# A change to a kernel

A Trainium2 kernel in raw Bass. Each change is traced through the code before it is run; then its result is given, and at the end why.

## The inputs

The reference program's inputs, by name, type and shape:

~~~text
L0_attn_x: float32 [2, 1024, 512]
L0_attn_w_qkv: float32 [3072, 512]
L0_attn_w_o: float32 [512, 2048]
L0_attn_qn_g: float32 [128]
L0_attn_qn_b: float32 [128]
L0_attn_kn_g: float32 [128]
L0_attn_kn_b: float32 [128]
L0_ffn_wq_gate: int32 [1408, 512]
L0_ffn_s_gate: float32 [1408]
L0_ffn_wq_up: int32 [1408, 512]
L0_ffn_s_up: float32 [1408]
L0_ffn_wq_down: int32 [512, 1408]
L0_ffn_s_down: float32 [512]
~~~

## The kernel

This version passes the check below. Parts that the changes do not touch are left out, as marked.

~~~python
from contextlib import ExitStack
import concourse.bass as bass
from concourse import mybir
F32 = mybir.dt.float32
F32R = mybir.dt.float32r
BF16 = mybir.dt.bfloat16
I32 = mybir.dt.int32
ALU = mybir.AluOpType
ACT = mybir.ActivationFunctionType
AX_X = mybir.AxisListType.X
P = 128
B, S, DIM = 2, 1024, 512
H, HKV, D = 16, 4, 128
REP = H // HKV
HID = 1408
EPS = 1e-5
ZERO_POINT = 128.0
KC = DIM // P
NC = HID // P
TILES = B * S // P
TG = 4
TPG = TILES // TG
GTOK = TPG * P
QKV_TILES = (H + 2 * HKV)
NST = S // P
KV_COLS = (REP + 2) * D
QK_COLS = (REP + 1) * D
def ffn_events():
    first = [[] for _ in range(NC)]
    for c in range(NC - 1):
        first[c] = [("g", c + 1), ("u", c + 1), ("d", c + 1)]
# ... lines 32 to 46 left out
def ffn_block(nc, dram, scratch):
# ... lines 48 to 50 left out
    FIRST, MIDDLE, LAST = ffn_events()
    prologue = [("x", t) for t in range(TPG)] + [("g", 0), ("u", 0), ("d", 0)]
    def slots(tg):
        return FIRST if isinstance(tg, int) and tg == 0 else LAST if isinstance(tg, int) and tg == TG - 1 else MIDDLE
    def flat(by_slot):
        return [e for slot in by_slot for e in slot]
    lists = {"pro": prologue, "first": flat(FIRST), "middle": flat(MIDDLE), "last": flat(LAST)}
    def count(events, kinds):
        return sum(e[0] in kinds for e in events)
    def before(tg, kinds):
        if isinstance(tg, int) and tg == 0:
            return count(prologue, kinds)
        return count(prologue, kinds) + count(lists["first"], kinds) + (tg - 1) * count(lists["middle"], kinds)
    RAW = "gudqo"
    STAGED = "qo"
    PRE = "gudx"
    RAW_RING, STAGE_RING, X_RING, H_RING, GU_RING = 2, 2, 2, 2, 3
    ctx = ExitStack()
    with ctx:
        def sb(name, shape, dt=F32):
            return ctx.enter_context(nc.sbuf_tensor(name, shape, dt))
        def sem(name):
            return ctx.enter_context(nc.semaphore(name))
# ... lines 74 to 86 left out
        stats = sb("stats", [P, X_RING, 6])
# ... lines 88 to 93 left out
        prep = ctx.enter_context(nc.psum_tensor("prep", [P, DIM], F32))
        gu = ctx.enter_context(nc.psum_tensor("gu", [P, GU_RING, GTOK], F32))
        y = ctx.enter_context(nc.psum_tensor("y", [P, TPG, DIM], F32))
# ... lines 97 to 121 left out
        def walk(tg):
            seen = []
            for c, events in enumerate(slots(tg)):
                for n, e in enumerate(events):
                    yield c, n, e, list(seen)
                    seen.append(e)
        def prologue_walk():
            for n, e in enumerate(prologue):
                yield 0, n, e, prologue[:n]
        def index(tg, seen, kinds="gudqox"):
            if tg is None:
                return count(seen, kinds)
            return before(tg, kinds) + count(seen, kinds)
        def ring(tg, seen, kinds, n):
            return count(seen, kinds) % n
        def uses(events, kinds, n, slot):
            return len(range(slot, count(events, kinds), n))
        def ring_uses(tg, seen, kinds, n, slot):
            within = uses(seen, kinds, n, slot)
            if tg is None:
                return within
            pro = uses(prologue, kinds, n, slot)
            if isinstance(tg, int) and tg == 0:
                return pro + within
            return (pro + uses(lists["first"], kinds, n, slot) + within
                    + (tg - 1) * uses(lists["middle"], kinds, n, slot))
# ... lines 148 to 163 left out
        def all_walks(engine, body):
            body(None)
            body(0)
            with engine.Fori(1, TG - 1) as tg:
                body(tg)
            body(TG - 1)
        block = ctx.enter_context(nc.Block())
        @block.gpsimd
        def _(pool):
# ... lines 173 to 178 left out
            def rstd_of(n, slot):
                pool.wait_ge(moments_done, n + 1)
                pool.tensor_tensor(veps[:, slot, :], moments[:, slot, 1:2], eps_col[:, :], ALU.add).then_inc(veps_done, 1)
                pool.wait_ge(veps_done, n + 1)
                pool.tensor_tensor(rstd[:, slot, :], veps[:, slot, :], minus_half[:, :], ALU.pow).then_inc(rstd_done, 1)
            def low_of_h(n, s):
                pool.wait_ge(hhi_done, n + 1)
                pool.tensor_tensor(hT[:, s, 1, :], hf[:, s, :], hT[:, s, 0, :], ALU.subtract).then_inc(hlo_done, 1)
            def body(tg):
                events = prologue_walk() if tg is None else walk(tg)
                todo = {}
                for c, n, e, seen in events:
                    todo.setdefault(c, []).append((e, seen))
                for c in range(1 if tg is None else NC):
                    for e, seen in todo.get(c, []):
                        if e[0] == "x":
                            rstd_of(index(tg, seen, "x"), ring(tg, seen, "x", X_RING))
                    if tg is not None:
                        low_of_h(tg * NC + c, c % H_RING)
# ... lines 198 to 224 left out
            def store(tg, e, seen):
                kind, n = e
                if kind in STAGED:
                    slot = ring(tg, seen, STAGED, STAGE_RING)
                    done = 0 if isinstance(tg, int) and tg == 0 else before(tg, kind)
                    out = (wqkvT_out if kind == "q" else woT_out)[done + n]
                    sp.wait_ge(lo_done, index(tg, seen) + 1)
                    sp.dma_start(out, stage[:, slot].bitcast(F32)).then_inc(stage_out[slot], 16)
                if kind == "x" and n == TPG - 1:
                    group = 0 if tg is None else tg + 1
                    sp.wait_ge(lo_done, index(tg, seen) + 1)
                    sp.dma_start(xT_out[group], xT[:, group % 2].bitcast(F32)).then_inc(xT_stored, 16)
            def store_gate(tg, t):
                sp.wait_ge(g_done, tg * TPG + t + 1)
                sp.dma_start(gate_out[tg * TPG + t], gbuf[:, t % 2, :]).then_inc(g_out[t % 2], 16)
            def body(tg):
                events = [(c, e, seen) for c, _, e, seen in (prologue_walk() if tg is None else walk(tg))]
                for k in range(min(2, len(events))):
                    load(tg, *events[k][1:])
                at = 0
                for c in range(1 if tg is None else NC):
                    while at < len(events) and events[at][0] == c:
                        store(tg, *events[at][1:])
                        if at + 2 < len(events):
                            load(tg, *events[at + 2][1:])
                        at += 1
                    if c == 0 and tg is not None and not (isinstance(tg, int) and tg == 0):
                        for t in range(TPG):
                            store_gate(tg - 1, t)
# ... lines 254 to 264 left out
        def destination(tg, e, seen, part):
            kind, n = e
            if kind == "x":
                parity = 0 if tg is None else (tg + 1) % 2
                return xT[:, parity, n, part]
            if kind in "gu":
                return (wgT if kind == "g" else wuT)[:, part, :, n * P:(n + 1) * P]
            if kind == "d":
                return wdT[:, part, n, :].rearrange("p (c n) -> p c n", c=KC)
            return stage[:, ring(tg, seen, STAGED, STAGE_RING), part]
# ... lines 275 to 295 left out
            def silu(tg, c):
                n = tg * NC + c
                act.wait_ge(gate_done, n + 1)
                if c >= H_RING:
                    act.wait_ge(hlo_done, n - H_RING + 1)
                elif not (isinstance(tg, int) and tg == 0):
                    act.wait_ge(hlo_done, tg * NC)
                act.activation(hf[:, c % H_RING, :], gu[:, (2 * c) % GU_RING, :], ACT.Silu,
                               scale=s_col[:, 0, c:c + 1]).then_inc(silu_done, 1)
            def high_of_h(tg, c):
                n = tg * NC + c
                act.wait_ge(h_done, n + 1)
                if c >= H_RING:
                    act.wait_ge(down_done, n - H_RING + 1)
                elif not (isinstance(tg, int) and tg == 0):
                    act.wait_ge(down_done, tg * NC - (1 - c) if c else tg * NC)
                act.copy(hT[:, c % H_RING, 0, :], hf[:, c % H_RING, :]).then_inc(hhi_done, 1)
            def gates(tg):
                for t in range(TPG):
                    act.wait_ge(yscaled, tg * TPG + t + 1)
                    act.activation(gbuf[:, t % 2, :], gbuf[:, t % 2, :], ACT.Silu).then_inc(g_done, 1)
            def body(tg):
                todo = {}
                for c, n, e, seen in (prologue_walk() if tg is None else walk(tg)):
                    todo.setdefault(c, []).append((e, seen))
                if tg is None:
                    for e, seen in todo[0]:
                        high(tg, e, seen)
                    return
                for c in range(NC):
                    events = todo.get(c, [])
                    for k, step in enumerate((lambda: silu(tg, c), lambda: high_of_h(tg, c), lambda: None, lambda: None)):
                        if k < len(events):
                            high(tg, *events[k])
                        step()
                    if c == 0 and not (isinstance(tg, int) and tg == 0):
                        gates(tg - 1)
# ... lines 333 to 335 left out
        def _(dve):
            def ready(tg, e, seen):
                kind, n = e
                if kind in "gud":
# ... lines 340 to 342 left out
                    dve.tensor_scalar(raw[:, slot, :], raw[:, slot, :].bitcast(I32), -ZERO_POINT, None,
                                      ALU.add).then_inc(pre_done, 1)
                if kind == "x":
                    slot = ring(tg, seen, "x", X_RING)
                    k = index(tg, seen, "x")
                    dve.wait_ge(x_in[slot], 16 * (ring_uses(tg, seen, "x", X_RING, slot) + 1))
                    dve.bn_stats(stats[:, slot, :], xin[:, slot, :]).then_inc(stats_done, 1)
                    dve.wait_ge(stats_done, k + 1)
                    dve.tensor_copy(touched[:, :], stats[:, slot, 0:1])
                    dve.bn_aggr(moments[:, slot, :], stats[:, slot, :]).then_inc(moments_done, 1)
                    dve.wait_ge(rstd_done, k + 1)
                    dve.tensor_scalar(xin[:, slot, :], xin[:, slot, :], moments[:, slot, 0:1], rstd[:, slot, :],
                                      ALU.subtract, ALU.mult).then_inc(pre_done, 1)
            def low(tg, e, seen):
                dve.wait_ge(hi_done, index(tg, seen) + 1)
                dve.tensor_tensor(destination(tg, e, seen, 1), bank, destination(tg, e, seen, 0),
                                  ALU.subtract).then_inc(lo_done, 1)
            def gated(tg, c):
                n = tg * NC + c
                dve.wait_ge(up_done, n + 1)
                dve.wait_ge(silu_done, n + 1)
                dve.scalar_tensor_tensor(hf[:, c % H_RING, :], gu[:, (2 * c + 1) % GU_RING, :], s_col[:, 1, c:c + 1],
                                         hf[:, c % H_RING, :], ALU.mult, ALU.mult).then_inc(h_done, 1)
            def scale_y(tg):
                dve.wait_ge(down_done, (tg + 1) * NC)
                for t in range(TPG):
                    if t >= 2 or not (isinstance(tg, int) and tg == 0):
                        dve.wait_ge(g_out[t % 2], 16 * (tg * (TPG // 2) + t // 2))
                    dve.tensor_tensor(gbuf[:, t % 2, :], y[:, t, :], sd_row[:, :], ALU.mult).then_inc(yscaled, 1)
            def body(tg):
                todo = {}
                events = [(c, e, seen) for c, _, e, seen in (prologue_walk() if tg is None else walk(tg))]
                for c, e, seen in events:
                    todo.setdefault(c, []).append((e, seen))
                following = [(e, seen) for _, e, seen in events][1:]
                if tg is None:
                    ready(tg, *todo[0][0])
                    for e, seen in todo[0]:
                        if following:
                            ready(tg, *following.pop(0))
                        low(tg, e, seen)
                    return
                ready(tg, *events[0][1:])
                for c in range(NC):
                    slot_events = todo.get(c, [])
                    for k in range(4):
                        if k < len(slot_events):
                            if following:
                                ready(tg, *following.pop(0))
                            low(tg, *slot_events[k])
                        if k == 1:
                            gated(tg, c)
                    if c == 0 and not (isinstance(tg, int) and tg == 0):
                        scale_y(tg - 1)
# ... lines 397 to 400 left out
        def _(pe):
            pe.wait_ge(ident_ready, 1)
            def turn(tg, e, seen):
                kind, n = e
                if kind in PRE:
# ... lines 406 to 409 left out
                i = index(tg, seen)
                if not (isinstance(i, int) and i == 0):
                    pe.wait_ge(lo_done, i)
                src = xin[:, ring(tg, seen, "x", X_RING), :] if kind == "x" else raw[:, ring(tg, seen, RAW, RAW_RING), :]
# ... lines 414 to 416 left out
            def hidden(tg, c, side):
                w = (wgT, wuT)[side]
                use = 2 * c + side
                if use >= GU_RING:
                    n = tg * NC + (use - GU_RING) // 2
                    pe.wait_ge(silu_done if (use - GU_RING) % 2 == 0 else h_done, n + 1)
                elif not (isinstance(tg, int) and tg == 0):
                    pe.wait_ge(silu_done, tg * NC)
                    pe.wait_ge(h_done, tg * NC)
# ... lines 426 to 432 left out
            def down(tg, c):
                pe.wait_ge(hlo_done, tg * NC + c + 1)
                if c == 0 and not (isinstance(tg, int) and tg == 0):
                    pe.wait_ge(yscaled, tg * TPG)
                for t in range(TPG):
                    for hp, wp in ((0, 0), (0, 1), (1, 0)):
                        last = pe.matmul(y[:, t, :], hT[:, c % H_RING, hp, t * P:(t + 1) * P], wdT[:, wp, c, :],
                                         start=(c == 0 and hp == wp == 0), stop=(c == NC - 1 and hp == 1))
                last.then_inc(down_done, 1)
            def body(tg):
                todo = {}
                for c, n, e, seen in (prologue_walk() if tg is None else walk(tg)):
                    todo.setdefault(c, []).append((e, seen))
                if tg is None:
                    for e, seen in todo[0]:
                        turn(tg, e, seen)
                    pe.wait_ge(lo_done, len(prologue))
                    return
                for c in range(NC):
                    events = todo.get(c, [])
                    if c == 0:
                        pe.wait_ge(lo_done, before(tg, "gudqox"))
                    elif isinstance(tg, int) and tg == 0:
                        pe.wait_ge(lo_done, before(0, "gudqox") + sum(len(s) for s in FIRST[:c]))
                    steps = [lambda: hidden(tg, c, 0), lambda: hidden(tg, c, 1)]
                    if c > 0:
                        steps.append(lambda: down(tg, c - 1))
                    elif not (isinstance(tg, int) and tg == 0):
                        steps.append(lambda: down(tg - 1, NC - 1))
                    else:
                        steps.append(lambda: None)
                    for k, step in enumerate(steps):
                        if k < len(events):
                            turn(tg, *events[k])
                        step()
                    if len(events) > 3:
                        turn(tg, *events[3])
            all_walks(pe, body)
            down(TG - 1, NC - 1)
QT = 4
UNITS = 2 * REP
HALF = NST // 2
HEAD_RING = 4
LAG = 2
PT_RING = 3
MASKED = -3.0e38
def blocks_of(u):
    return QT * (u // REP + 1)
def blocks_before(u):
    return sum(blocks_of(v) for v in range(u))
BLOCKS = blocks_before(UNITS)
FRONT = ()
STAGES = (("qkv", 0), ("norm", 1), ("affine", 2), ("rope", 4), ("turn", 5))
def token_tiles(tiles, at, gap):
    return [(at + gap * m + late, (kind, n)) for m, n in enumerate(tiles) for kind, late in STAGES]
def opening():
    order = {kind: m for m, kind in enumerate(("turn", "rope", "norm", "affine", "qkv"))}
    placed = sorted(token_tiles(range(HALF), 0, 2), key=lambda p: (p[0], order[p[1][0]]))
    return [step for _, step in placed] + [("spare_k",)] + [("S", 0, t) for t in range(QT)] + [("spare_v",)]
def schedule(another):
    order = {kind: m for m, kind in enumerate(("turn", "rope", "norm", "affine", "qkv"))}
    beside = token_tiles(range(HALF, NST), 0, 2)
    first = blocks_before(REP)
    if another:
        beside += token_tiles(range(HALF), first + 1, 4)
    beside += [(first + late, ("out", t)) for t, late in enumerate((3, 4, 6, 7))]
    blocks = [(u, j) for u in range(UNITS) for j in range(blocks_of(u))]
    steps = []
    for k, (u, j) in enumerate(blocks):
        steps.append(("T", u, j))
        here = sorted((step for at, step in beside if at == k), key=lambda e: order.get(e[0], 9))
        steps += [step for step in here if step[0] in FRONT]
        if another and (u, j) == (UNITS - 1, 0):
            steps.append(("spare_k",))
        if u + 1 < UNITS or another:
            where = (0, 0, 1, 1) if blocks_of(u) == QT else (0, 1, 2, 3)
            steps += [("S", (u + 1) % UNITS, t) for t in range(QT) if where[t] == j]
        steps += [step for step in here if step[0] not in FRONT]
        if k >= LAG:
            steps.append(("PV", *blocks[k - LAG]))
            if another and blocks[k - LAG] == (UNITS - 1, HALF - 1):
                steps.append(("spare_v",))
    steps += [("PV", *e) for e in blocks[-LAG:]]
    steps += [("out", QT + t) for t in range(QT)]
    return steps
def attention_block(nc, dram, scratch, out):
    x, cos, ssin, norms = (dram[k] for k in ("x", "cos", "ssin", "norms"))
    xT_in, wqkvT_in, woT_in, gate_in = scratch
    HEADS = REP + 1
    ctx = ExitStack()
    with ctx:
        def sb(name, shape, dt=F32):
            return ctx.enter_context(nc.sbuf_tensor(name, shape, dt))
        def sem(name):
            return ctx.enter_context(nc.semaphore(name))
        wT = sb("wT", [P, 2, KC, KV_COLS], F32R)
        woT = sb("woT", [P, 2, REP, DIM], F32R)
        xt = sb("xt", [P, 2, 2, KC, P], F32R)
        qk = sb("qk", [P, 2, HEADS, S], F32R)
        v = sb("v", [P, 2, NST, D], F32R)
        k_spare = sb("k_spare", [P, 2, HALF * P], F32R)
        v_spare = sb("v_spare", [P, 2, HALF, D], F32R)
        pbuf = sb("pbuf", [P, 2, sum(QT + t + 1 for t in range(QT)) * P])
        pT = sb("pT", [P, PT_RING, 2, QT * P], F32R)
        aT = sb("aT", [P, 2, REP, QT * P], F32R)
        yacc = sb("yacc", [P, NST, DIM])
        cos_sb = sb("cos_sb", [P, NST, D // 2])
        ssin_sb = sb("ssin_sb", [P, NST, D])
        rows = sb("rows", [P, 2, HEADS, D])
        heads = sb("heads", [P, HEAD_RING, QK_COLS])
        rotated = sb("rotated", [P, QK_COLS])
        xg = sb("xg", [P, 2, 2, DIM])
# ... lines 545 to 547 left out
        zeros = sb("zeros", [P, P])
        stats = sb("stats2", [P, 2, HEADS, 6])
        moments = sb("moments2", [P, 2, HEADS, 2])
        veps = sb("veps2", [P, 2, HEADS])
# ... lines 552 to 560 left out
        mask = pbuf[:, 1, 0:P]
        s_ps = ctx.enter_context(nc.psum_tensor("s_ps", [P, 2, S], F32))
        t_ps = ctx.enter_context(nc.psum_tensor("t_ps", [P, 2, QT * P], F32))
        o_ps = ctx.enter_context(nc.psum_tensor("o_ps", [P, 2, QT * P], F32))
        consts_made = sem("consts_made")
        consts_ready = sem("consts_ready")
        tables_in = sem("tables_in")
        rows_ready = sem("rows_ready")
        w_in = sem("w_in")
        wo_in = sem("wo_in")
        xt_in = [sem(f"xt_in{i}") for i in range(2)]
        qkv_done = sem("qkv_done")
        stats_done = sem("stats_done2")
        moments_done = sem("moments_done2")
        veps_done = sem("veps_done2")
        rstd_done = sem("rstd_done2")
        nbias_done = sem("nbias_done")
        norm_done = sem("norm_done")
        vhi_done = sem("vhi_done")
        vlo_done = sem("vlo_done")
        raw_done = sem("raw_done")
        affine_step = sem("affine_step")
        affine_done = sem("affine_done")
        cosed = sem("cosed")
        rope_done = sem("rope_done")
        turned = sem("turned2")
        qkhi_done = sem("qkhi_done")
        qklo_done = sem("qklo_done")
        khi_moved = sem("khi_moved")
        klo_moved = sem("klo_moved")
        v_free = sem("v_free")
        vhi_moved = sem("vhi_moved")
        vlo_moved = sem("vlo_moved")
        s_done = sem("s_done")
        max_done = sem("max_done")
        exp_done = sem("exp_done")
        linv_done = sem("linv_done")
        p_done = sem("p_done")
        pt_turned = sem("pt_turned")
        pthi_done = sem("pthi_done")
        ptlo_done = sem("ptlo_done")
        pv_done = sem("pv_done")
        ahi_done = sem("ahi_done")
# ... lines 604 to 611 left out
        def every_head(engine, body):
            body(-1, True, False)
            for b in range(B):
                with engine.Fori(b * HKV, (b + 1) * HKV - 1) as it:
                    body(it, True, False)
                body((b + 1) * HKV - 1, b + 1 < B, True)
        def steps_of(it, another):
            steps = opening() if isinstance(it, int) and it < 0 else schedule(another)
            held = [("S", 0, QT - 2), ("S", 0, QT - 1)]
            if isinstance(it, int) and it < 0:
                held = [None, None]
            at = 0
            for step in steps:
                slot = last = None
                if step[0] in ("S", "qkv", "turn"):
                    slot, last = at % 2, (held[at % 2], at < 2)
                    held[at % 2] = step
                    at += 1
                yield step, slot, last
        def tile_count(it, n):
            return HALF + it * NST + (n + HALF) % NST
        def s_count(it, u, t):
            return it * (UNITS * QT) + (u * QT + t if u else UNITS * QT + t)
        def cols(t, u):
            return (QT * (u // REP) + t + 1) * P
        def weights(u, t, c0, c1):
            at = sum(QT + s + 1 for s in range(t)) * P
            return pbuf[:, u % 2, at + c0:at + c1]
        def first_col(u, j):
            r = j - QT * (u // REP)
            return min(max(r, 0), 2) * P
        def out_bank(i):
            return 1 if i < QT else i % 2
        def k_place(n, part):
            if n < HALF:
                return k_spare[:, part, n * P:(n + 1) * P]
            return qk[:, part, REP, n * P:(n + 1) * P]
        def v_place(n, part):
            return v_spare[:, part, n, :] if n < HALF else v[:, part, n, :]
        def results_before(it):
            return (it // HKV) * NST
        block = ctx.enter_context(nc.Block())
        @block.sync
        def _(sp):
            def load_w(kv):
                for s, tile in enumerate([kv * REP + h for h in range(REP)] + [H + kv, H + HKV + kv]):
                    sp.dma_start(wT[:, :, :, s * D:(s + 1) * D].bitcast(F32), wqkvT_in[tile]).then_inc(w_in, 16)
            def load_x(it, b, n):
                k = tile_count(it, n)
                if not (isinstance(k, int) and k < 2):
                    sp.wait_ge(qkv_done, k - 1)
                sp.dma_start(xt[:, n % 2].bitcast(F32), xT_in[b * (TG // B) + n // TPG, :, n % TPG]).then_inc(xt_in[n % 2], 16)
# ... lines 664 to 666 left out
            for part in range(2):
                for dst, src in ((rows[:, part, 0:REP, :], norms[part]), (rows[:, part, REP:HEADS, :], norms[2 + part])):
                    sp.dma_start(dst, src.rearrange("(o a d) -> o a d", o=1, a=1).to_broadcast([P, dst.shape[1], D])).then_inc(tables_in, 16)
            sp.dma_start(cos_sb[:, :, :], cos).then_inc(tables_in, 16)
            sp.dma_start(ssin_sb[:, :, :], ssin).then_inc(tables_in, 16)
            load_x(-1, 0, 2)
            load_x(-1, 0, 3)
            def head(it, b, another, final):
                kv = it - b * HKV
                load_x(it, b, HALF)
                load_x(it, b, HALF + 1)
                sp.wait_ge(out_done, 1 + it * NST)
                for h in range(REP):
                    sp.dma_start(woT[:, :, h, :].bitcast(F32), woT_in[kv * REP + h]).then_inc(wo_in, 16)
                load_x(it, b, HALF + 2)
                load_x(it, b, HALF + 3)
                if final:
                    load_result(it, 0)
                    load_result(it, 1)
                if another:
                    sp.wait_ge(qkv_done, tile_count(it, NST - 1) + 1)
                    load_w(0 if final else kv + 1)
                    for n in range(HALF):
                        load_x(it, b + 1 if final else b, n)
                if final:
                    for i in range(NST):
                        k = results_before(it) + i
                        sp.wait_ge(fin_done, k + 1)
                        sp.dma_start(out[k], xg[:, i % 2, 0, :]).then_inc(stored[i % 2], 16)
                        if i + 2 < NST:
                            load_result(it, i + 2)
            def load_result(it, i):
                k = results_before(it) + i
                if k >= 2:
                    sp.wait_ge(stored[i % 2], 16 * (k // 2))
                sp.dma_start(xg[:, i % 2, 0, :], x[k]).then_inc(xg_in[i % 2], 16)
                sp.dma_start(xg[:, i % 2, 1, :], gate_in[k]).then_inc(xg_in[i % 2], 16)
# ... lines 704 to 707 left out
            for i in range(2):
                sp.wait_ge(stored[i], 16 * (B * NST // 2))
        @block.gpsimd
        def _(pool):
            pool.memset(ident[:, :], 0.0).then_inc(consts_made, 1)
            pool.memset(mask, 0.0).then_inc(consts_made, 1)
            pool.memset(zeros[:, :], 0.0).then_inc(consts_made, 1)
            pool.memset(minus_half[:, :], -0.5).then_inc(consts_made, 1)
            pool.memset(minus_one[:, :], -1.0).then_inc(consts_made, 1)
            pool.memset(eps_col[:, :], EPS).then_inc(consts_made, 1)
            pool.wait_ge(consts_made, 6)
            pool.affine_select(out=ident[:, :], in_=ident[:, :], compare_op=ALU.not_equal, fill=1.0,
                               base=0, pattern=[[-1, P]], channel_multiplier=1).then_inc(consts_made, 1)
            pool.affine_select(out=mask, in_=mask, compare_op=ALU.is_ge, fill=MASKED,
                               base=0, pattern=[[-1, P]], channel_multiplier=1).then_inc(consts_made, 1)
            pool.wait_ge(consts_made, 8)
            pool.tensor_copy(identb[:, :], ident[:, :]).then_inc(consts_ready, 1)
            pool.tensor_copy(maskb[:, :], mask).then_inc(consts_ready, 1)
            pool.memset(yacc[:, :, :], 0.0).then_inc(yzero, 1)
            pool.wait_ge(rows_ready, 2)
            def body(it, another, final):
                for (kind, *a), _, _ in steps_of(it, another):
                    if kind == "qkv":
                        n, = a
                        k = tile_count(it, n)
                        pool.wait_ge(moments_done, k + 1)
                        if not (isinstance(k, int) and k < 2):
                            pool.wait_ge(norm_done, k - 1)
                        pool.tensor_tensor(veps[:, n % 2, :], moments[:, n % 2, :, 1],
                                           eps_col[:, :].to_broadcast([P, HEADS]), ALU.add).then_inc(veps_done, 1)
                        pool.wait_ge(veps_done, k + 1)
                        pool.tensor_tensor(rstd[:, n % 2, :], veps[:, n % 2, :],
                                           minus_half[:, :].to_broadcast([P, HEADS]), ALU.pow).then_inc(rstd_done, 1)
                    if kind == "affine":
                        n, = a
                        k = tile_count(it, n)
                        y = heads[:, n % HEAD_RING, :].rearrange("p (h d) -> p h d", d=D)
                        pool.wait_ge(norm_done, k + 1)
                        pool.tensor_tensor(y, y, rows[:, 0], ALU.mult).then_inc(affine_step, 1)
                        pool.wait_ge(affine_step, 2 * k + 1)
                        pool.tensor_tensor(y, y, rows[:, 1], ALU.add).then_inc(affine_step, 1)
                        pool.wait_ge(affine_step, 2 * k + 2)
                        if not (isinstance(k, int) and k < 1):
                            pool.wait_ge(rope_done, k)
                        y = heads[:, n % HEAD_RING, :].rearrange("p (h s d) -> p h s d", s=2, d=D // 2)
                        r = rotated[:, :].rearrange("p (h s d) -> p h s d", s=2, d=D // 2)
                        for s in range(2):
                            sine = ssin_sb[:, n:n + 1, s * (D // 2):(s + 1) * (D // 2)].to_broadcast([P, HEADS, D // 2])
                            last = pool.tensor_tensor(r[:, :, s, :], y[:, :, 1 - s, :], sine, ALU.mult)
                        last.then_inc(affine_done, 1)
                    if kind == "S":
                        u, t = a
                        k = s_count(it, u, t)
                        pool.wait_ge(exp_done, k + 1)
                        pool.tensor_tensor(linv[:, u % 2, t:t + 1], lsum[:, u % 2, t:t + 1], minus_one[:, :],
                                           ALU.pow).then_inc(linv_done, 1)
                        pool.wait_ge(linv_done, k + 1)
                        w = weights(u, t, 0, cols(t, u))
                        pool.tensor_tensor(w, w, linv[:, u % 2, t:t + 1].to_broadcast([P, cols(t, u)]),
                                           ALU.mult).then_inc(p_done, 1)
            every_head(pool, body)
        @block.scalar
        def _(act):
            def body(it, another, final):
                for (kind, *a), slot, _ in steps_of(it, another):
                    if kind == "qkv":
                        n, = a
                        k = tile_count(it, n)
                        act.wait_ge(qkv_done, k + 1)
                        act.copy(v_place(n, 0), s_ps[:, slot, QK_COLS:KV_COLS]).then_inc(vhi_done, 1)
                        if not (isinstance(k, int) and k < HEAD_RING):
                            act.wait_ge(turned, k - HEAD_RING + 1)
                        act.copy(heads[:, n % HEAD_RING, :], s_ps[:, slot, 0:QK_COLS]).then_inc(raw_done, 1)
                    if kind == "norm":
                        n, = a
                        k = tile_count(it, n)
                        act.wait_ge(nbias_done, k + 1)
                        for h in range(HEADS):
                            y = heads[:, n % HEAD_RING, h * D:(h + 1) * D]
                            last = act.activation(y, y, ACT.Identity, bias=nbias[:, n % 2, h:h + 1], scale=rstd[:, n % 2, h:h + 1])
                        last.then_inc(norm_done, 1)
                    if kind == "turn":
                        n, = a
                        act.wait_ge(turned, tile_count(it, n) + 1)
                        src = s_ps[:, slot, 0:QK_COLS].rearrange("p (h t) -> p h t", t=P)
                        act.copy(qk[:, 0, 0:REP, n * P:(n + 1) * P], src[:, 0:REP, :])
                        act.copy(k_place(n, 0), src[:, REP, :]).then_inc(qkhi_done, 1)
                    if kind == "spare_k":
                        act.wait_ge(qkhi_done, tile_count(it, HALF - 1) + 1)
                        if not (isinstance(it, int) and it < 0):
                            act.wait_ge(s_done, s_count(it, UNITS - 1, QT - 1) + 1)
                        act.copy(qk[:, 0, REP, 0:HALF * P], k_spare[:, 0, :]).then_inc(khi_moved, 1)
                    if kind == "spare_v":
                        act.wait_ge(vhi_done, tile_count(it, HALF - 1) + 1)
                        if not (isinstance(it, int) and it < 0):
                            act.wait_ge(v_free, it + 1)
                        act.copy(v[:, 0, 0:HALF, :], v_spare[:, 0]).then_inc(vhi_moved, 1)
                    if kind == "S":
                        u, t = a
                        act.wait_ge(max_done, s_count(it, u, t) + 1)
                        act.activation(weights(u, t, 0, cols(t, u)), s_ps[:, slot, 0:cols(t, u)], ACT.Exp,
                                       bias=nmax[:, u % 2, t:t + 1], scale=1.0,
                                       accum_out=lsum[:, u % 2, t:t + 1]).then_inc(exp_done, 1)
                    if kind == "T":
                        u, j = a
                        k, c = blocks_before(u) + j, first_col(u, j)
                        act.wait_ge(pt_turned, it * BLOCKS + k + 1)
                        act.copy(pT[:, k % PT_RING, 0, c:], t_ps[:, k % 2, c:]).then_inc(pthi_done, 1)
                    if kind == "PV" and a[1] == blocks_of(a[0]) - 1:
                        u = a[0]
                        act.wait_ge(pv_done, it * UNITS + u + 1)
                        act.copy(aT[:, 0, u % REP, :], o_ps[:, u % 2, :]).then_inc(ahi_done, 1)
            act.wait_ge(consts_ready, 2)
            every_head(act, body)
        @block.vector
        def _(dve):
            dve.sem_inc(added, 1)
            dve.wait_ge(tables_in, 96)
            for part in range(2):
                dve.tensor_scalar(rows[:, part, 0:REP, :], rows[:, part, 0:REP, :], D ** -0.5, None,
                                  ALU.mult).then_inc(rows_ready, 1)
            dve.wait_ge(yzero, 1)
            def body(it, another, final):
                for (kind, *a), slot, _ in steps_of(it, another):
                    if kind == "qkv":
                        n, = a
                        k = tile_count(it, n)
                        dve.wait_ge(vhi_done, k + 1)
                        dve.wait_ge(raw_done, k + 1)
                        dve.tensor_tensor(v_place(n, 1), s_ps[:, slot, QK_COLS:KV_COLS], v_place(n, 0),
                                          ALU.subtract).then_inc(vlo_done, 1)
                        for h in range(HEADS):
                            last = dve.bn_stats(stats[:, n % 2, h, :], heads[:, n % HEAD_RING, h * D:(h + 1) * D])
                        last.then_inc(stats_done, 1)
                        dve.wait_ge(stats_done, k + 1)
                        dve.tensor_copy(touched[:, :], stats[:, n % 2, HEADS - 1, 0:1])
                        for h in range(HEADS):
                            last = dve.bn_aggr(moments[:, n % 2, h, :], stats[:, n % 2, h, :])
                        last.then_inc(moments_done, 1)
                    if kind == "norm":
                        n, = a
                        k = tile_count(it, n)
                        dve.wait_ge(rstd_done, k + 1)
                        if not (isinstance(k, int) and k < 2):
                            dve.wait_ge(norm_done, k - 1)
                        dve.scalar_tensor_tensor(nbias[:, n % 2, :], moments[:, n % 2, :, 0], -1.0, rstd[:, n % 2, :],
                                                 ALU.mult, ALU.mult).then_inc(nbias_done, 1)
                    if kind == "rope":
                        n, = a
                        k = tile_count(it, n)
                        y = heads[:, n % HEAD_RING, :]
                        dve.wait_ge(affine_done, k + 1)
                        dve.tensor_tensor(y.rearrange("p (h d) -> p h d", d=D // 2), y.rearrange("p (h d) -> p h d", d=D // 2),
                                          cos_sb[:, n:n + 1, :].to_broadcast([P, 2 * HEADS, D // 2]), ALU.mult).then_inc(cosed, 1)
                        dve.wait_ge(cosed, k + 1)
                        dve.tensor_tensor(y, y, rotated[:, :], ALU.add).then_inc(rope_done, 1)
                    if kind == "turn":
                        n, = a
                        dve.wait_ge(qkhi_done, tile_count(it, n) + 1)
                        src = s_ps[:, slot, 0:QK_COLS].rearrange("p (h t) -> p h t", t=P)
                        here = qk[:, :, 0:REP, n * P:(n + 1) * P]
                        dve.tensor_tensor(here[:, 1], src[:, 0:REP, :], here[:, 0], ALU.subtract)
                        dve.tensor_tensor(k_place(n, 1), src[:, REP, :], k_place(n, 0), ALU.subtract).then_inc(qklo_done, 1)
                    if kind == "spare_k":
                        dve.wait_ge(qklo_done, tile_count(it, HALF - 1) + 1)
                        if not (isinstance(it, int) and it < 0):
                            dve.wait_ge(s_done, s_count(it, UNITS - 1, QT - 1) + 1)
                        dve.tensor_copy(qk[:, 1, REP, 0:HALF * P], k_spare[:, 1, :]).then_inc(klo_moved, 1)
                    if kind == "spare_v":
                        dve.wait_ge(vlo_done, tile_count(it, HALF - 1) + 1)
                        if not (isinstance(it, int) and it < 0):
                            dve.wait_ge(v_free, it + 1)
                        dve.tensor_copy(v[:, 1, 0:HALF, :], v_spare[:, 1]).then_inc(vlo_moved, 1)
                    if kind == "S":
                        u, t = a
# ... lines 883 to 896 left out
                    if kind == "out":
                        i, = a
                        dve.wait_ge(out_done, 1 + it * NST + i + 1)
                        dve.tensor_tensor(yacc[:, i, :], yacc[:, i, :], o_ps[:, out_bank(i), :], ALU.add).then_inc(added, 1)
                        if final:
                            k = results_before(it) + i
                            dve.wait_ge(added, 1 + it * NST + i + 1)
                            dve.wait_ge(xg_in[i % 2], 32 * (k // 2 + 1))
                            dve.tensor_tensor(yacc[:, i, :], yacc[:, i, :], xg[:, i % 2, 1, :], ALU.mult).then_inc(gated, 1)
                            dve.wait_ge(gated, k + 1)
                            dve.tensor_tensor(xg[:, i % 2, 0, :], yacc[:, i, :], xg[:, i % 2, 0, :], ALU.add).then_inc(fin_done, 1)
                            if another:
                                dve.wait_ge(fin_done, k + 1)
                                dve.memset(yacc[:, i, :], 0.0)
            every_head(dve, body)
        @block.tensor
        def _(pe):
            pe.sem_inc(out_done, 1)
            pe.wait_ge(consts_ready, 2)
            def wait_for_slot(it, last):
                step, earlier = last
                if step is None:
                    return
                kind, *a = step
                it = it - 1 if earlier else it
                if kind == "S":
                    pe.wait_ge(exp_done, s_count(it, *a) + 1)
                if kind == "qkv":
                    pe.wait_ge(vlo_done, tile_count(it, *a) + 1)
                if kind == "turn":
                    pe.wait_ge(qklo_done, tile_count(it, *a) + 1)
            def body(it, another, final):
                for (kind, *a), slot, last_use in steps_of(it, another):
                    if slot is not None:
                        wait_for_slot(it, last_use)
                    if kind == "qkv":
                        n, = a
                        k = tile_count(it, n)
                        if n == 0:
                            pe.wait_ge(w_in, (it + 2) * (16 * (REP + 2)))
                        pe.wait_ge(xt_in[n % 2], (it * (NST // 2) + HALF // 2 + ((n + HALF) % NST) // 2 + 1) * 16)
                        for c in range(KC):
                            for xp, wp in ((0, 0), (0, 1), (1, 0)):
                                lhs = xt[:, n % 2, xp, c, :]
                                first, final_one = c == 0 and xp == wp == 0, c == KC - 1 and xp == 1
                                pe.matmul(s_ps[:, slot, 0:REP * D], lhs, wT[:, wp, c, 0:REP * D], start=first, stop=final_one)
                                last = pe.matmul(s_ps[:, slot, REP * D:KV_COLS], lhs, wT[:, wp, c, REP * D:],
                                                 start=first, stop=final_one)
                        last.then_inc(qkv_done, 1)
                    if kind == "turn":
                        n, = a
                        pe.wait_ge(rope_done, tile_count(it, n) + 1)
                        for h in range(HEADS):
                            last = pe.transpose(s_ps[:, slot, h * P:(h + 1) * P], heads[:, n % HEAD_RING, h * D:(h + 1) * D], ident[:, :])
                        last.then_inc(turned, 1)
                    if kind == "S":
                        u, t = a
                        h, i = u % REP, QT * (u // REP) + t
                        if u == 0 and t == 0:
                            pe.wait_ge(qklo_done, tile_count(it, HALF - 1) + 1)
                            pe.wait_ge(khi_moved, it + 2)
                            pe.wait_ge(klo_moved, it + 2)
                        if u == REP:
                            pe.wait_ge(qklo_done, tile_count(it, HALF + t) + 1)
                        wide = -(-cols(t, u) // 256) * 256
                        for c0 in range(0, wide, 512):
                            c1 = min(wide, c0 + 512)
                            masked = c0 <= i * P < c1
                            for n, (qp, kp) in enumerate(((0, 0), (0, 1), (1, 0))):
                                last = pe.matmul(s_ps[:, slot, c0:c1], qk[:, qp, h, i * P:(i + 1) * P], qk[:, kp, REP, c0:c1],
                                                 start=n == 0, stop=n == 2 and not masked)
                            if masked:
                                last = pe.matmul(s_ps[:, slot, i * P:(i + 1) * P], identb[:, :], maskb[:, :],
                                                 start=False, stop=True)
                        last.then_inc(s_done, 1)
                    if kind == "T":
                        u, j = a
                        k = blocks_before(u) + j
                        if j == 0:
                            pe.wait_ge(p_done, it * UNITS * QT + (u + 1) * QT)
                        if k >= 2:
                            pe.wait_ge(ptlo_done, it * BLOCKS + k - 1)
                        for t in range(first_col(u, j) // P, QT):
                            seen = j <= QT * (u // REP) + t
                            src = weights(u, t, j * P, (j + 1) * P) if seen else zeros[:, :]
                            last = pe.transpose(t_ps[:, k % 2, t * P:(t + 1) * P], src, ident[:, :])
                        last.then_inc(pt_turned, 1)
                    if kind == "PV":
# ... lines 985 to 987 left out
                        if j == 0:
                            if u == 0:
                                pe.wait_ge(added, 1 + it * NST)
                                pe.wait_ge(vhi_moved, it + 1)
                                pe.wait_ge(vlo_moved, it + 1)
                            if u == REP + 1:
                                pe.wait_ge(added, 1 + it * NST + QT)
                            if u >= 2:
                                pe.wait_ge(alo_done, it * UNITS + u - 1)
                        for n, (vp, pp) in enumerate(((0, 0), (0, 1), (1, 0))):
                            last = pe.matmul(o_ps[:, u % 2, c:], v[:, vp, j, :], pT[:, k % PT_RING, pp, c:],
                                             start=j == 0 and n == 0, stop=j == blocks_of(u) - 1 and n == 2)
                        if j == blocks_of(u) - 1:
                            last.then_inc(pv_done, 1)
                        elif (u, j) == (UNITS - 1, HALF - 1):
                            last.then_inc(v_free, 1)
                    if kind == "out":
# ... lines 1005 to 1008 left out
                        elif i < QT:
                            pe.wait_ge(added, 1 + it * NST + i)
                        elif i == QT:
                            pe.wait_ge(alo_done, it * UNITS + UNITS)
                        elif i >= QT + 2:
                            pe.wait_ge(added, 1 + it * NST + i - 1)
                        t = i % QT
                        for h in range(REP):
# ... lines 1017 to 1021 left out
INPUTS = {"x": "L0_attn_x", "wqkv": "L0_attn_w_qkv", "wo": "L0_attn_w_o", "wg": "L0_ffn_wq_gate",
          "wu": "L0_ffn_wq_up", "wd": "L0_ffn_wq_down", "sg": "L0_ffn_s_gate", "su": "L0_ffn_s_up",
          "sd": "L0_ffn_s_down", "qg": "L0_attn_qn_g", "qb": "L0_attn_qn_b", "kg": "L0_attn_kn_g", "kb": "L0_attn_kn_b"}
NORMS = ("qg", "qb", "kg", "kb")
def build_program(nc, t, out):
    xT = nc.dram_tensor("xT_scratch", [TG, P, TPG, 2, KC, P], F32, kind="Internal").ap()
    wqkvT = nc.dram_tensor("wqkvT_scratch", [QKV_TILES, P, 2, KC, P], F32, kind="Internal").ap()
    woT = nc.dram_tensor("woT_scratch", [H, P, 2, KC, P], F32, kind="Internal").ap()
    gate = nc.dram_tensor("gate_scratch", [TILES, P, DIM], F32, kind="Internal").ap()
# ... lines 1031 to 1044 left out
def kernel(**inputs):
# ... lines 1046 to 1056 left out
    handles = {k: nc.dram_tensor(f"in_{k}", a.shape, mybir.dt.from_np(a.dtype), kind="ExternalInput").ap()
               for k, a in arrays.items()}
    out = nc.dram_tensor("out_x", (B, S, DIM), F32, kind="ExternalOutput").ap()
# ... lines 1060 to 1063 left out
~~~

## The check

Each version is built for the chip and then run in the instruction-level simulator with its race detector on. The run must end, and the outputs must be finite and agree with the reference within bounds. A version can fail by a data race, a semaphore race, a deadlock, NaN or inf, wrong values, a read of memory that it has not written, or a refusal by the build. The simulator fills memory that was never written with NaN and refuses most reads of bytes that still belong to an earlier tile.

## Change 1, to the kernel above

~~~diff
--- before.py
+++ after.py
@@ -481,33 +481,40 @@
 def blocks_before(u):
     return sum(blocks_of(v) for v in range(u))
 BLOCKS = blocks_before(UNITS)
-FRONT = ()
-STAGES = (("qkv", 0), ("norm", 1), ("affine", 2), ("rope", 4), ("turn", 5))
+STAGES = (("qkv", 0), ("stats", 1), ("norm", 2), ("affine", 3), ("rope", 5), ("turn", 6))
+ORDER = {kind: m for m, kind in enumerate(("turn", "rope", "norm", "affine", "stats", "qkv"))}
+SECOND_AT, SECOND_GAP = 0, 2
+FIRST_AT, FIRST_GAP = 17, 4
+OUT_AT = (3, 4, 6, 7)
 def token_tiles(tiles, at, gap):
     return [(at + gap * m + late, (kind, n)) for m, n in enumerate(tiles) for kind, late in STAGES]
 def opening():
-    order = {kind: m for m, kind in enumerate(("turn", "rope", "norm", "affine", "qkv"))}
-    placed = sorted(token_tiles(range(HALF), 0, 2), key=lambda p: (p[0], order[p[1][0]]))
+    placed = sorted(token_tiles(range(HALF), 0, 2), key=lambda p: (p[0], ORDER[p[1][0]]))
     return [step for _, step in placed] + [("spare_k",)] + [("S", 0, t) for t in range(QT)] + [("spare_v",)]
+def maxima_first(steps):
+    steps, at = list(steps), 0
+    while at + 1 < len(steps):
+        if steps[at][0][0] == "T" and steps[at + 1][0][0] == "S":
+            steps[at], steps[at + 1] = steps[at + 1], steps[at]
+        at += 1
+    return steps
 def schedule(another):
-    order = {kind: m for m, kind in enumerate(("turn", "rope", "norm", "affine", "qkv"))}
-    beside = token_tiles(range(HALF, NST), 0, 2)
+    beside = token_tiles(range(HALF, NST), SECOND_AT, SECOND_GAP)
     first = blocks_before(REP)
     if another:
-        beside += token_tiles(range(HALF), first + 1, 4)
-    beside += [(first + late, ("out", t)) for t, late in enumerate((3, 4, 6, 7))]
+        beside += token_tiles(range(HALF), FIRST_AT, FIRST_GAP)
+    beside += [(first + late, ("out", t)) for t, late in enumerate(OUT_AT)]
     blocks = [(u, j) for u in range(UNITS) for j in range(blocks_of(u))]
     steps = []
     for k, (u, j) in enumerate(blocks):
         steps.append(("T", u, j))
-        here = sorted((step for at, step in beside if at == k), key=lambda e: order.get(e[0], 9))
-        steps += [step for step in here if step[0] in FRONT]
+        here = sorted((step for at, step in beside if at == k), key=lambda e: ORDER.get(e[0], 9))
         if another and (u, j) == (UNITS - 1, 0):
             steps.append(("spare_k",))
         if u + 1 < UNITS or another:
             where = (0, 0, 1, 1) if blocks_of(u) == QT else (0, 1, 2, 3)
             steps += [("S", (u + 1) % UNITS, t) for t in range(QT) if where[t] == j]
-        steps += [step for step in here if step[0] not in FRONT]
+        steps += here
         if k >= LAG:
             steps.append(("PV", *blocks[k - LAG]))
             if another and blocks[k - LAG] == (UNITS - 1, HALF - 1):
@@ -579,7 +586,8 @@
         vhi_done = sem("vhi_done")
         vlo_done = sem("vlo_done")
         raw_done = sem("raw_done")
-        affine_step = sem("affine_step")
+        scaled = sem("scaled")
+        shifted = sem("shifted")
         affine_done = sem("affine_done")
         cosed = sem("cosed")
         rope_done = sem("rope_done")
@@ -727,7 +735,7 @@
             pool.wait_ge(rows_ready, 2)
             def body(it, another, final):
                 for (kind, *a), _, _ in steps_of(it, another):
-                    if kind == "qkv":
+                    if kind == "stats":
                         n, = a
                         k = tile_count(it, n)
                         pool.wait_ge(moments_done, k + 1)
@@ -742,11 +750,9 @@
                         n, = a
                         k = tile_count(it, n)
                         y = heads[:, n % HEAD_RING, :].rearrange("p (h d) -> p h d", d=D)
-                        pool.wait_ge(norm_done, k + 1)
-                        pool.tensor_tensor(y, y, rows[:, 0], ALU.mult).then_inc(affine_step, 1)
-                        pool.wait_ge(affine_step, 2 * k + 1)
-                        pool.tensor_tensor(y, y, rows[:, 1], ALU.add).then_inc(affine_step, 1)
-                        pool.wait_ge(affine_step, 2 * k + 2)
+                        pool.wait_ge(scaled, k + 1)
+                        pool.tensor_tensor(y, y, rows[:, 1], ALU.add).then_inc(shifted, 1)
+                        pool.wait_ge(shifted, k + 1)
                         if not (isinstance(k, int) and k < 1):
                             pool.wait_ge(rope_done, k)
                         y = heads[:, n % HEAD_RING, :].rearrange("p (h s d) -> p h s d", s=2, d=D // 2)
@@ -828,7 +834,7 @@
                                   ALU.mult).then_inc(rows_ready, 1)
             dve.wait_ge(yzero, 1)
             def body(it, another, final):
-                for (kind, *a), slot, _ in steps_of(it, another):
+                for (kind, *a), slot, _ in maxima_first(steps_of(it, another)):
                     if kind == "qkv":
                         n, = a
                         k = tile_count(it, n)
@@ -836,6 +842,9 @@
                         dve.wait_ge(raw_done, k + 1)
                         dve.tensor_tensor(v_place(n, 1), s_ps[:, slot, QK_COLS:KV_COLS], v_place(n, 0),
                                           ALU.subtract).then_inc(vlo_done, 1)
+                    if kind == "stats":
+                        n, = a
+                        k = tile_count(it, n)
                         for h in range(HEADS):
                             last = dve.bn_stats(stats[:, n % 2, h, :], heads[:, n % HEAD_RING, h * D:(h + 1) * D])
                         last.then_inc(stats_done, 1)
@@ -852,6 +861,11 @@
                             dve.wait_ge(norm_done, k - 1)
                         dve.scalar_tensor_tensor(nbias[:, n % 2, :], moments[:, n % 2, :, 0], -1.0, rstd[:, n % 2, :],
                                                  ALU.mult, ALU.mult).then_inc(nbias_done, 1)
+                    if kind == "affine":
+                        n, = a
+                        y = heads[:, n % HEAD_RING, :].rearrange("p (h d) -> p h d", d=D)
+                        dve.wait_ge(norm_done, tile_count(it, n) + 1)
+                        dve.tensor_tensor(y, y, rows[:, 0], ALU.mult).then_inc(scaled, 1)
                     if kind == "rope":
                         n, = a
                         k = tile_count(it, n)
~~~

### Trace

1. The diff, hunk by hunk.
- Hunk 1: adds a "stats" stage at offset 1 and moves norm to 2, affine to 3, rope to 5, turn to 6. `FIRST_AT` = 17 equals the old `first + 1` (`blocks_before(4)` = 16). Adds `maxima_first`. Touches step order, `s_ps` slots, the `heads` ring.
- Hunk 2: `affine_step` becomes `scaled` and `shifted`.
- Hunk 3: GpSimd's veps/rstd code moves from "qkv" to "stats".
- Hunk 4: GpSimd's multiply by `rows[:, 0]` and its `norm_done` wait go; it waits on `scaled`, then `shifted`.
- Hunk 5: VectorE walks `maxima_first(steps_of(...))`.
- Hunk 6: `bn_stats`/`bn_aggr` move to "stats".
- Hunk 7: VectorE gets an "affine" step: wait `norm_done`, multiply `heads`, increment `scaled`.

2. Positions. Tile m of the second half starts at 2m: qkv 0,2,4,6; stats 1,3,5,7; norm 2,4,6,8; affine 3,5,7,9; rope 5,7,9,11; turn 6,8,10,12. The last turn, at 12, comes before S(4,t), issued at k = 12,12,13,13. At k=12 the steps are T(3,0), S(4,0), S(4,1), then `here` = turn(7). S(4,0) waits `qklo_done` for tile 4, S(4,1) for tile 5, S(4,2) at k=13 for tile 6, S(4,3) for tile 7, turned at k=12. No wait points forward.

3. Do S(4,0)/S(4,1) read k columns not yet written? `cols(0,4)` = 640, `wide` = 768, so tiles 0..5 are read. `cols(1,4)` = 768, tiles 0..5. Tile 5's qklo is not waited for by S(4,0) directly. `wait_for_slot` covers it: turn(5) at k=8 held a slot, and its next user (S(3,3) at k=9) waited `qklo_done` on TensorE. S(4,2): `cols` = 896, `wide` = 1024, tiles 0..7, with an explicit wait for tile 6 only. Tile 7's k is written by ScalarE and VectorE after turn(7), at k=12. In the old code turn(7) sat at 11.

4. Slots around it. Slot users in order: S(4,0) on slot a, S(4,1) on slot b, turn(7) on slot a, then at k=13 S(4,2) on slot b, S(4,3) on slot a. `wait_for_slot` for S(4,2) has `last` = S(4,1), so it waits `exp_done` only. The wait `pe.wait_ge(qklo_done, tile_count(it, HALF + t) + 1)` with t=2 names tile 6. The matmul reads `qk[:, kp, REP, c0:c1]` with c0=512, c1=1024, which includes columns 896..1023. Those are `k_place(7, part)` = `qk[:, part, REP, 896:1024]`.

5. Is the read ordered by another chain? TensorE order: turn(7), PV(blocks[10]), T(3,1) at k=13, S(4,2). T at k=13 waits `ptlo_done >= it*BLOCKS + 12`, the low copy of T at k=11, which VectorE issues before its turn(7). PV(blocks[10]) = PV(2,2); its first lines are left out (985 to 987), and it concerns block 10, earlier still. `exp_done` for S(4,1): ScalarE order is exp S(4,0), exp S(4,1), then the turn(7) copies, so it precedes them. T(3,1) has j=1, no `p_done` wait. No printed wait ties S(4,2) to ScalarE's `act.copy(k_place(n, 0), ...)` or VectorE's `k_place(n, 1)` write for n=7.

6. Why the old schedule had it ordered. There turn(7) came at k=11: slots ran turn(7) on a, S(4,0) on b, S(4,1) on a. S(4,1)'s `wait_for_slot` waited `qklo_done` for tile 7, so S(4,2) was behind it. The later turn removes that cover. The extra columns 896..1023 of `s_ps` are beyond `cols` and unused by the Exp, but the access to `qk` is still unordered. On `it` = 0 these bytes have no earlier writer in this block: the opening writes only `k_spare` and `qk[:, :, REP, 0:512]`. TensorE can issue S(4,2) once exp S(4,1) ends, the same moment ScalarE starts its two turn copies, of which the k copy is second, and VectorE's subtraction follows that. So the read either races the write or precedes it. Either way no semaphore orders them, on every head.

7. Earlier even-t cases. With `wide` rounded to 256, S(4,0) reads one tile ahead (5, covered in step 3). S(0,t) reads up to column 512, covered by `khi_moved`/`klo_moved`. In the opening `spare_k` follows all turns. Nothing earlier fails here.

8. First-half tiles: bases 17,21,25,29; last turn at 35. `spare_k` is at (7,0), k = 16+24 = 40. Its wait on `qkhi_done` points back.

9. `heads` ring. ScalarE's qkv of tile k waits `turned >= k-3`. Ring 4, gap 2: qkv(m+4) would be at 2m+8, after turn at 2m+6. Across halves, tile 0 at 17 reuses tile 4's slot, turned at 6. Closed.

10. "stats" on VectorE reads `heads` with no wait of its own. The `raw_done` wait of the same tile's qkv step lies earlier in the VectorE stream. `moments[n%2]` rewrite at stats(m+2), position 2m+5, comes after VectorE's norm(m), which waited `rstd_done`, and affine(m), which waited on `norm_done` behind `nbias_done`. Ordered.

11. Affine chain: `norm_done` → VectorE multiply → `scaled` → GpSimd add → `shifted` → `affine_done` → rope. One increment each per tile, counts k+1. `rows[:, 0]` was scaled by VectorE itself with only `rows_ready`, which VectorE never waits on. Indirectly, GpSimd waits `rows_ready` 2 before its rstd, and VectorE waits `rstd_done` before norm, so the read is behind it. All operands are SBUF from partition 0.

12. `maxima_first`. T then S,S: the loop bubbles T past both S steps. VectorE's S and T bodies are left out (883 to 896). TensorE's S steps after T(k) wait on `exp_done`, `vlo_done` or `qklo_done` of earlier steps, not `ptlo_done` of k, so no cycle is visible. ScalarE copies T(k) before the exp, needing only `pt_turned`. At k=40 `spare_k` follows T, so no swap. S(u+1,1) waits for a slot held by a step before T(k), all issued earlier on VectorE. No deadlock shows.

13. Weighing. The unordered pair is TensorE's read of `qk[:, :, REP, 896:1024]` in S(4,2) against the turn(7) writes, first met at `it` = 0, k=13. It is present on every schedule as a missing order. If the read lands first it also meets bytes not yet written through `qk`; a refusal of the read is the second possibility. The forecast is a data race.

Verdict before the run: it fails with a data race (chance of passing: 7 in 100).

### Result

The version failed with a data race.

~~~text
RaceCondition: Single-core race (core 0)
READ(qk) without proper synchronization with prior op WRITE(qk) which is Activation instruction #300, but this READ is only synchronized with Activation instructions through #298.
Prior Instruction I-5415 : ACT TensorCopy out=[dt.float32r@qk_set+4992:[[10240, 128], [1, 128]]] in=[dt.float32@s_ps_set+1536:[[2048, 128], [1, 128]]]  update:S[qkhi_done]++1
Current Instruction I-9434 :  PE Matmult out=[dt.float32@s_ps_set+512:[[2048, 128], [1, 512]]] in=[dt.float32r@qk_set+4608:[[10240, 128], [1, 512]], dt.float32r@qk_set+768:[[10240, 128], [1, 128]]] start_tensor_calc=True stop_tensor_calc=False tile_size=(128, 128) tile_position=(0, 0) 
~~~

## Trying a fix

Steps 4 to 6 found this: Activation write qk+4992 is 4096 + 896, tile 7's high k; the PE read from 4608 spans 512 columns in S(4,2), whose wait names tile 6. The wait must name the widened read's last tile, `t | 1`, which mends S(4,0) too.

~~~diff
--- before.py
+++ after.py
@@ -972,5 +972,5 @@
                             pe.wait_ge(klo_moved, it + 2)
                         if u == REP:
-                            pe.wait_ge(qklo_done, tile_count(it, HALF + t) + 1)
+                            pe.wait_ge(qklo_done, tile_count(it, HALF + (t | 1)) + 1)
                         wide = -(-cols(t, u) // 256) * 256
                         for c0 in range(0, wide, 512):
~~~

`qklo_done` follows `qkhi_done`, so one wait orders both writes of tile 7 before S(4,2). Tile 5 is turned at k = 8 and tile 7 at k = 12, before their waits at 12 and 13, and neither ScalarE nor VectorE needs S(4,2) to finish turn(7), so no cycle arises. The split affine chain and `maxima_first` recount cleanly; the left-out VectorE S and T bodies are the remaining risk. Chance of passing: 88 in 100.

The patched version passed the check.

The pass confirms that the named wait was what S(4,2) lacked; the patched version was not run on a chip. The patch cures the fault: S(4,2) can no longer start before tile 7's key split ends, an overlap given up. "which mends S(4,0) too" overstates: step 3 shows that `wait_for_slot` already ordered tile 5, so that change only makes the order explicit. The forecast's remark on the VectorE bodies rested on left-out lines.

## Why change 1 failed

The deciding rule: every column that TensorE reads, padding included, must be ordered after its write on another engine, by the read's own wait or by an earlier one. `wide = -(-cols(t, u) // 256) * 256` and the wait with `HALF + t` disagree already in the passing kernel. There turn(7) sat at block 11 and S(4,1) took its slot, so `wait_for_slot` supplied tile 7's `qklo_done` before S(4,2).

Likely only the checker objects: the raced keys feed only score columns that the Exp, which reads `0:cols(t, u)`, leaves out. VectorE's S step is left out, and a chip was not run.

The trace in hindsight. Step 4 decided it by setting the wait for tile 6 against the read of columns 512..1023, and step 6 named the lost cover.

Step 6 is false in "the opening writes only `k_spare` and `qk[:, :, REP, 0:512]`": its turns also write `qk[:, :, 0:REP, 0:512]`. Key columns 896..1023 still have no earlier writer. Step 2 is false in "The last turn, at 12, comes before S(4,t)": turn(7) follows S(4,0) and S(4,1) and precedes only S(4,2) and S(4,3), as the step's next sentences list.

Steps 5 and 12 rested in part on left-out lines. The message bears out step 5, and the patched version keeps `maxima_first` and passes, so it does not deadlock in the simulator. The read-first case of step 13 is the same access, and the added wait removes it together with the race.

To carry over. When a change moves a producer later in a hand-built schedule, compare each consumer's explicit wait with the range it actually reads, padding included. Then recount which step last held its PSUM slot, because that slot wait may have been the only order.
